# A change to a kernel

A Trainium2 kernel in Tile for eight cores. Each change is traced through the code before it is run; then its result is given, and at the end why.

## The inputs

From the reference program:

~~~python
kernel_name = 'mk_adaln_d1_jaxref_r8_7c14a1'
~~~

The reference program's inputs, by name, type and shape, before any split over the cores:

~~~text
L0_attn_x: bfloat16 [8, 512, 128]
L0_attn_A: bfloat16 [64, 64]
L0_attn_Bw: bfloat16 [64, 128]
L0_attn_Bb: bfloat16 [64]
L0_attn_Cw: bfloat16 [128, 64]
L0_attn_Cb: bfloat16 [128]
L0_attn_Dw: bfloat16 [128, 128]
L0_attn_Db: bfloat16 [128]
L0_attn_W_ih: bfloat16 [384, 128]
L0_attn_b_ih: bfloat16 [384]
L0_attn_W_hh: bfloat16 [384, 128]
L0_attn_b_hh: bfloat16 [384]
L0_attn_proj_w: bfloat16 [128, 128]
L0_attn_proj_b: bfloat16 [128]
L0_attn_gate_w: bfloat16 [2, 128]
L0_attn_gate_b: bfloat16 [2]
L0_ffn_gate_w: bfloat16 [8, 128]
L0_ffn_w1: bfloat16 [8, 128, 512]
L0_ffn_b1: bfloat16 [8, 512]
L0_ffn_w2: bfloat16 [8, 512, 128]
L0_ffn_b2: bfloat16 [8, 128]
L0_c: bfloat16 [8, 128]
L0_wmod: bfloat16 [128, 768]
~~~

## The kernel

This version passes the check below.

~~~python
from contextlib import ExitStack
from concourse import mybir
import concourse.bass as bass
from concourse.masks import make_identity
F32 = mybir.dt.float32
BF = mybir.dt.bfloat16
F16 = mybir.dt.float16
I32 = mybir.dt.int32
AF = mybir.ActivationFunctionType
ALU = mybir.AluOpType
AX = mybir.AxisListType
ET = mybir.EngineType
CORES = ("core_a", "core_b", "hbm")
T = 512
D = 128
NG = 13
WU = 64
C = 8
NJ = 32
TOL_G = 2.0 ** -5
TOL_S = 2.0 ** -4
def input_shard_spec():
    return {"L0_attn_x": (CORES, None, None), "L0_c": (CORES, None)}
def kernel(tc, ins, outs):
    nc = tc.nc
    out = outs[0]
    g = lambda n: ins["L0_attn_" + n]
    te, ve, se, gp, sy = nc.tensor, nc.vector, nc.scalar, nc.gpsimd, nc.sync
    with ExitStack() as ctx:
        cp = ctx.enter_context(tc.tile_pool(name="const", bufs=1))
        wk = ctx.enter_context(tc.tile_pool(name="work", bufs=2))
        pp = ctx.enter_context(tc.tile_pool(name="psum", bufs=1, space=bass.MemoryType.PSUM))
        def bank(tag, shape, dt=F32):
            return pp.tile(shape, dt, name=tag, tag=tag)
        def toks(i, off=0):
            lo = off + 256 * (i // 2) + i % 2
            return slice(lo, lo + 255, 2)
        def load(eng, name, shape, src):
            t = cp.tile(shape, BF, name=name)
            dst = t[:].rearrange("p (a b) d -> p a (b d)", b=2) if name == "x" else t[:]
            eng.dma_start(out=dst, in_=src)
            return t
        order = tc.manual_schedule(engines={ET.PE, ET.Activation, ET.DVE, ET.Pool})
        order.__enter__()
        zer = cp.tile([128, 4, 128], F16, name="zer")
        ve.memset(zer[:], 0.0)
        eps = cp.tile([128, 1], F32, name="eps")
        ve.memset(eps[:], 1e-5)
        x = load(sy, "x", [128, 4, D], ins["L0_attn_x"][0].rearrange("(a p b) d -> p a b d", p=128, b=2).rearrange("p a b d -> p a (b d)"))
        wmod = load(gp, "wmod", [128, 768], ins["L0_wmod"][:, :])
        wih = load(se, "wih", [128, 3, D], g("W_ih")[:, :].rearrange("(c p) d -> p c d", p=128))
        ccol = load(sy, "ccol", [128, 1], ins["L0_c"][0].unsqueeze(1))
        se.preload_act_table_set("natural_log_exp_and_others")
        whh = load(se, "whh", [128, 3, D], g("W_hh")[:, :].rearrange("(c p) d -> p c d", p=128))
        bih = load(sy, "bih", [1, 384], g("b_ih")[:].unsqueeze(0))
        bhh = load(sy, "bhh", [1, 384], g("b_hh")[:].unsqueeze(0))
        sBw = load(sy, "sBw", [64, D], g("Bw")[:, :])
        sA = load(sy, "sA", [64, 2, 64], g("A")[:, :].unsqueeze(1).to_broadcast([64, 2, 64]))
        bbr = load(sy, "bbr", [1, 2, 64], g("Bb")[:].unsqueeze(0).unsqueeze(0).to_broadcast([1, 2, 64]))
        idb = cp.tile([128, 128], BF, name="idb")
        make_identity(nc, idb[:])
        sDw = load(sy, "sDw", [128, D], g("Dw")[:, :])
        sPw = load(sy, "sPw", [128, D], g("proj_w")[:, :])
        sCw = load(sy, "sCw", [128, 2, 64], g("Cw")[:, :].unsqueeze(1).to_broadcast([128, 2, 64]))
        sgw = load(sy, "sgw", [2, D], g("gate_w")[:, :])
        cbr = load(sy, "cbr", [1, D], g("Cb")[:].unsqueeze(0))
        dbr = load(sy, "dbr", [1, D], g("Db")[:].unsqueeze(0))
        pbr = load(sy, "pbr", [1, D], g("proj_b")[:].unsqueeze(0))
        gbr = load(sy, "gbr", [1, 2], g("gate_b")[:].unsqueeze(0))
        fgw = load(sy, "fgw", [8, D], ins["L0_ffn_gate_w"][:, :])
        b1r = load(sy, "b1r", [32, D], ins["L0_ffn_b1"][:, :].rearrange("e (c p) -> (e c) p", p=128))
        b2r = load(sy, "b2r", [8, D], ins["L0_ffn_b2"][:, :])
        w2 = load(sy, "w2", [128, 32, D], ins["L0_ffn_w2"][:, :, :].rearrange("e (c p) h -> p (e c) h", p=128))
        w1 = load(sy, "w1", [128, 8, 512], ins["L0_ffn_w1"][:, :, :].rearrange("e h f -> h e f"))
        ones = cp.tile([1, D], BF, name="ones")
        gp.memset(ones[:], 1.0)
        idh = cp.tile([128, 128], F16, name="idh")
        gp.tensor_copy(idh[:], idb[:])
        atb = cp.tile([128, 128], BF, name="atb")
        gp.memset(atb[:], 0.0)
        bxp = cp.tile([128, WU + 256], F16, name="bxp")
        gp.memset(bxp[0:64, 0:WU], 0.0)
        G = [cp.tile([128, T + 2], F16, name=f"G{i}") for i in range(2)]
        for t_ in G:
            gp.memset(t_[:, 0:2], 0.0)
        GL = G[(NG - 1) % 2]
        INJ = cp.tile([128, 4, 4, 128], F16, name="INJ")
        nw = cp.tile([128, 192], F16, name="nw")
        idf = cp.tile([128, 128], F32, name="idf")
        w8 = cp.tile([128, 8], F32, name="w8")
        oneb = cp.tile([128, 1], BF, name="oneb")
        nid = nw[:, 64:192]
        gp.memset(nw[:], 0.0)
        gp.tensor_scalar(nid, idh[:], -1.0, None, ALU.mult)
        gp.tensor_copy(idf[:], idb[:])
        for e in range(8):
            gp.memset(w8[:, e:e + 1], float(8 - e))
        gp.memset(oneb[:], 1.0)
        hT = cp.tile([128, T], F16, name="hT")
        wihT = cp.tile([128, 3, D], BF, name="wihT")
        whhT = cp.tile([128, 3, D], BF, name="whhT")
        bwT = cp.tile([128, 64], BF, name="bwT")
        oW = cp.tile([128, 3, D], F16, name="oW")
        cwT, dwT, pwT = oW[:, 0, :], oW[:, 1, :], oW[:, 2, :]
        gwT = cp.tile([128, 2], BF, name="gwT")
        fb_ = cp.tile([128, 40], F32, name="fb_")
        fgT, b1T = fb_[:, 0:8], fb_[:, 8:40]
        modc = cp.tile([128, 4], F32, name="modc")
        bcol = cp.tile([128, 5], F32, name="bcol")
        gab = cp.tile([128, 2, D], F32, name="gab")
        gaB, gbB = gab[:, 0, :], gab[:, 1, :]
        gx = cp.tile([128, 4, 2], F32, name="gx")
        ybr = cp.tile([1, 2, D], F16, name="ybr")
        w2g = cp.tile([128, 32, D], BF, name="w2g")
        b2g = cp.tile([8, D], F16, name="b2g")
        S = cp.tile([128, 256], F16, name="S")
        Sw = cp.tile([128, NJ], F16, name="Sw")
        Shi = cp.tile([128, 256], BF, name="Shi")
        Slo = cp.tile([128, 256], BF, name="Slo")
        st = cp.tile([128, 4, 6], F32, name="st")
        mv = cp.tile([128, 4, 2], F32, name="mv")
        sd = cp.tile([128, 4], F32, name="sd")
        rs = cp.tile([128, 4], F32, name="rs")
        xn = cp.tile([128, 4, D], F16, name="xn")
        csb = cp.tile([128, 128], F16, name="csb")
        cc_ = cp.tile([128, 3], F32, name="cc_")
        def keep_clock(n):
            warm = bank("X3", [128, 512])
            for _ in range(n):
                te.matmul(warm[:], zer[:, 0, :], zer[:].rearrange("p a b -> p (a b)"), start=True, stop=True)
        keep_clock(8)
        wtp = bank("ZA", [128, 3, D], BF)
        for k in range(3):
            te.transpose(wtp[:, k, :], wih[:, k, :], idb[:])
        for i in range(4):
            ve.bn_stats(st[:, i, :], x[:, i, :])
        ve.tensor_scalar(cc_[:, 0:1], ccol[:], -80.0, None, ALU.max)
        for i in range(4):
            ve.bn_aggr(mv[:, i, :], st[:, i, :])
        se.activation(cc_[:, 1:2], cc_[:, 0:1], AF.Exp, scale=-1.0)
        se.activation(sd[:], mv[:, :, 1], AF.Ln, bias=eps[:])
        ve.tensor_scalar(cc_[:, 1:2], cc_[:, 1:2], 1.0, None, ALU.add)
        ve.reciprocal(cc_[:, 2:3], cc_[:, 1:2])
        ve.tensor_scalar(csb[:], ccol[:].to_broadcast([128, 128]), cc_[:, 2:3], None, ALU.mult)
        se.activation(rs[:], sd[:], AF.Exp, scale=-0.5)
        se.copy(wihT[:], wtp[:])
        se.preload_act_table_set("silu_and_others")
        keep_clock(4)
        mcp = bank("X0", [128, 16])
        xtp = bank("ZB", [128, T], F16)
        for k, j in enumerate((1, 0, 4, 3)):
            te.matmul(mcp[:, k:k + 1], wmod[:, j * D:(j + 1) * D], csb[:, 0:1], start=True, stop=True)
        for i in range(4):
            ve.tensor_scalar(xn[:, i, :], x[:, i, :], mv[:, i, 0:1], rs[:, i:i + 1], ALU.subtract, ALU.mult)
            te.transpose(xtp[:, i * D:(i + 1) * D], xn[:, i, :], idh[:])
        ve.tensor_copy(modc[:], mcp[:, 0:4])
        ve.tensor_scalar(modc[:, 0:4:2], mcp[:, 0:4:2], 1.0, None, ALU.add)
        mcq = bank("X1", [128, 16])
        for k in range(3):
            te.matmul(mcq[:, k:k + 1], bih[:, k * D:(k + 1) * D], ones[:, 0:1], start=True, stop=k == 2)
            if k < 2:
                te.matmul(mcq[:, k:k + 1], bhh[:, k * D:(k + 1) * D], ones[:, 0:1], start=False, stop=True)
        te.matmul(mcq[:, 3:4], bhh[:, 256:384], ones[:, 0:1], start=True, stop=True)
        te.matmul(mcq[:, 4:5], bbr[:].rearrange("o a b -> o (a b)"), ones[:, 0:1], start=True, stop=True)
        stp = bank("s1", [128, 128], BF)
        te.transpose(stp[:, 64:128], sBw[:], idb[0:64, 0:64])
        te.transpose(stp[:, 0:64], sA[:].rearrange("m a k -> m (a k)"), idb[0:64, 0:64])
        ile = lambda ap: ap.rearrange("d (q p) -> d p q", q=2)
        two = lambda ap: ap.rearrange("d (p q) -> d p q", q=2)
        ve.tensor_scalar(two(hT[:, 0:256]), ile(xtp[:, 0:256]), modc[:, 0:1], modc[:, 1:2], ALU.mult, ALU.add)
        se.activation(two(hT[:, 256:512]), ile(xtp[:, 256:512]), AF.Identity, bias=modc[:, 1:2], scale=modc[:, 0:1])
        ve.tensor_copy(bcol[:], mcq[:, 0:5])
        ve.tensor_scalar(bcol[:, 3:4], mcq[:, 3:4], 0.5, None, ALU.mult)
        ve.tensor_copy(bwT[:], stp[:, 64:128])
        def gate_in(h, k, tag):
            ip = bank(tag, [128, 256])
            te.matmul(ip[:], wihT[:, k, :], hT[:, 256 * h:256 * h + 256], start=True, stop=True)
            dst = INJ[:, 2 * h:2 * h + 2, k + 1, :]
            src = ip[:].rearrange("p (s t) -> p s t", s=2)
            if k == 1:
                ve.tensor_scalar(dst, src, bcol[:, k:k + 1], None, ALU.add)
            else:
                se.activation(dst, src, AF.Identity, bias=bcol[:, k:k + 1])
        gate_in(0, 0, "X1")
        gate_in(0, 1, "X2")
        bp = bank("s0", [128, WU + 256])
        te.matmul(bp[0:64, 0:256], bwT[:], hT[:, 0:256], start=True, stop=True)
        te.matmul(bp[64:128, :], bwT[:], hT[:, 256 - WU:512], start=True, stop=True)
        ve.tensor_scalar(bxp[64:128, :], bp[64:128, :], bcol[64:128, 4:5], None, ALU.add)
        se.activation(bxp[0:64, WU:], bp[0:64, 0:256], AF.Identity, bias=bcol[0:64, 4:5])
        gate_in(0, 2, "X3")
        ve.tensor_scalar(INJ[:, :, 0, :], zer[:], bcol[:, 3:4], None, ALU.add)
        ve.tensor_copy(atb[0:64, 0:64], stp[0:64, 0:64])
        ve.tensor_copy(atb[64:128, 64:128], stp[64:128, 0:64])
        wtq = bank("ZA", [128, 3, D], BF)
        for k in range(3):
            te.transpose(wtq[:, k, :], whh[:, k, :], idb[:])
        gate_in(1, 0, "X0")
        gate_in(1, 1, "X1")
        gate_in(1, 2, "X2")
        ve.tensor_copy(whhT[:, 0:2, :], wtq[:, 0:2, :])
        ve.tensor_scalar(whhT[:, 2, :], wtq[:, 2, :], 0.5, None, ALU.mult)
        order.__exit__(None, None, None)
        order = tc.manual_schedule(engines={ET.DVE, ET.Pool})
        order.__enter__()
        state = [None]
        step_no = [-WU]
        live = {}
        def ssm_pe():
            s = step_no[0]
            if s >= C:
                return
            p = bank(f"s{s % 2}", [128, NJ])
            i0 = WU + s
            te.matmul(p[:], idh[:], bxp[:, i0:i0 + 8 * (NJ - 1) + 1:8], start=True, stop=state[0] is None)
            if state[0] is not None:
                te.matmul(p[:], atb[:], state[0], start=False, stop=True)
            live["p"] = p
        def ssm_act():
            s = step_no[0]
            if s >= C:
                return
            step_no[0] += 1
            if s >= 0:
                o = S[:, s:s + 8 * (NJ - 1) + 1:8]
            elif s == -1:
                o = Sw[:]
            else:
                o = wk.tile([128, NJ], F16, name="ss")[:]
            se.activation(o, live["p"][:], AF.Silu)
            state[0] = o
        X = {}
        Z = [bank(z_, [128, 4, 128]) for z_ in ("ZA", "ZB")]
        U = {}
        NU = 4 * NG
        zt = [[cp.tile([128, 130], F16, name=f"z{j}_{q}") for q in range(2)] for j in range(4)]
        for j in range(4):
            for q in range(2):
                gp.memset(zt[j][q][:, 0:2], 0.0)
        def unit(u):
            if u not in U:
                j = u % 4
                U[u] = {q: wk.tile([128, 128], F16, name=f"{q}{j}")[:] for q in ("tr", "tz", "zc", "pm", "nn")}
                U[u]["z"] = zt[j][(u // 4) % 2]
            return U[u]
        def zr(u, q):
            return Z[(u + 1 + q) % 2][:, 2 * ((u % 4) // 2) + q, :]
        def pe_inj(u):
            if 4 <= u < NU:
                if u % 4 not in X:
                    X[u % 4] = bank(f"X{u % 4}", [128, 2, 128])
                te.matmul(X[u % 4][:], idh[:], INJ[:, u % 4, 0:2, :], start=True, stop=False, skip_group_check=True)
        def pe_w(u):
            if 4 <= u < NU:
                k, j = u // 4, u % 4
                hp = G[(k - 1) % 2][:, 128 * j + 1:128 * j + 129]
                te.matmul(X[j][:, 1, :], whhT[:, 0, :], hp, start=False, stop=False, skip_group_check=True)
                te.matmul(X[j][:, 0, :], whhT[:, 2, :], hp, start=False, stop=True, skip_group_check=True)
        def pe_wz(u):
            if 4 <= u < NU:
                k, j = u // 4, u % 4
                hp = G[(k - 1) % 2][:, 128 * j + 1:128 * j + 129]
                te.matmul(zr(u, 0), idh[:], INJ[:, j, 2, :], start=True, stop=False, skip_group_check=True)
                te.matmul(zr(u, 0), whhT[:, 1, :], hp, start=False, stop=True, skip_group_check=True)
        def act_r(u):
            if u < NU:
                j, t_ = u % 4, unit(u)
                se.activation(t_["tr"], X[j][:, 1, :] if u >= 4 else INJ[:, j, 1, :], AF.Tanh, scale=0.5)
        def act_z(u):
            if u < NU:
                j, t_ = u % 4, unit(u)
                se.activation(t_["tz"], zr(u, 0) if u >= 4 else INJ[:, j, 2, :], AF.Tanh, scale=0.5)
        def pool_z(u):
            if u < NU:
                t_ = unit(u)
                gp.tensor_scalar(t_["zc"], t_["tz"], -0.5, 0.5, ALU.mult, ALU.add)
                gp.tensor_scalar(t_["z"][:, 2:130], t_["tz"], 0.5, 0.5, ALU.mult, ALU.add)
        def dve_pm(u):
            if u < NU:
                j, t_ = u % 4, unit(u)
                ve.scalar_tensor_tensor(t_["pm"], t_["tr"], 1.0, X[j][:, 0, :] if u >= 4 else INJ[:, j, 0, :], ALU.add, ALU.mult)
        def pe_pm(u):
            if u < NU:
                te.matmul(zr(u, 1), idh[:], INJ[:, u % 4, 3, :], start=True, stop=False, skip_group_check=True)
                te.matmul(zr(u, 1), idh[:], unit(u)["pm"], start=False, stop=True, skip_group_check=True)
        def act_n(u):
            if u < NU:
                se.activation(unit(u)["nn"], zr(u, 1), AF.Tanh)
        def dve_b(u):
            if 0 <= u:
                t_, lo = unit(u), 128 * (u % 4)
                ve.tensor_tensor(G[(u // 4) % 2][:, lo + 2:lo + 130], t_["zc"], t_["nn"], ALU.mult)
        def dve_scan(u):
            if 0 <= u:
                g_ = G[(u // 4) % 2][:, 128 * (u % 4) + 1:128 * (u % 4) + 130]
                ve.tensor_tensor_scan(g_, unit(u)["z"][:, 1:130], g_, 0.0, ALU.mult, ALU.add)
        extra = {}
        def later(n, f):
            extra.setdefault(n, []).append(f)
        ab = cp.tile([128, 256], F32, name="ab")
        sg = cp.tile([128, 256], F32, name="sg")
        gt = cp.tile([128, 4, 2], F32, name="gt")
        cd = cp.tile([1, D], F32, name="cd")
        mbp = bank("X3", [128, 256])
        te.matmul(mbp[:, 0:128], csb[:], wmod[:, 256:384], start=True, stop=True)
        te.matmul(mbp[:, 128:256], csb[:], wmod[:, 640:768], start=True, stop=True)
        tw = bank("X2", [128, 512], BF)
        te.transpose(tw[:, 384:386], sgw[:], idb[0:2, 0:2])
        te.transpose(tw[:, 0:128], sCw[:].rearrange("f a s -> f (a s)"), idb[:])
        te.transpose(tw[:, 128:256], sDw[:], idb[:])
        te.transpose(tw[:, 256:384], sPw[:], idb[:])
        te.transpose(tw[:, 386:394], fgw[:], idb[0:8, 0:8])
        te.transpose(tw[:, 394:426], b1r[:], idb[0:32, 0:32])
        def prep_gate():
            p = bank("X3", [128, 4, 2])
            for i in range(4):
                te.matmul(p[:, i, :], hT[:, toks(i)], gwT[:], start=True, stop=False)
                te.matmul(p[:, i, :], ones[:], gbr[:], start=False, stop=True)
            se.activation(gt[:], p[:], AF.Tanh, scale=0.5)
        def prep(n):
            if n == -2:
                ve.tensor_scalar(ab[:], mbp[:], -1.0, 0.25, ALU.mult, ALU.max)
                ve.tensor_copy(gwT[:], tw[:, 384:386])
            elif n == -1:
                ve.tensor_tensor(ab[:], mbp[:], ab[:], ALU.max)
                ve.tensor_scalar(sg[:], mbp[:], 0.0, 2.0, ALU.is_ge, ALU.mult)
                prep_gate()
            elif n == 0:
                ve.scalar_tensor_tensor(gab[:].rearrange("p a d -> p (a d)"), sg[:], -1.0, ab[:], ALU.add, ALU.mult)
            elif n == 1:
                ve.tensor_tensor(oW[:], tw[:, 0:384].rearrange("p (a d) -> p a d", a=3),
                                 gab[:, 0:1, :].to_broadcast([128, 3, D]), ALU.mult)
                ve.tensor_copy(fb_[:], tw[:, 386:426])
            elif n == 8:
                ve.tensor_scalar(gx[:], gt[:], 0.5, 0.5, ALU.mult, ALU.add)
                ve.tensor_tensor(cd[:], cbr[:], dbr[:], ALU.add)
            elif n == 12:
                ve.tensor_tensor(ybr[:, 0, :], cd[:], gab[0:1, 0, :], ALU.mult)
            elif n == 16:
                ve.tensor_tensor(ybr[:, 1, :], pbr[:], gab[0:1, 0, :], ALU.mult)
            elif n == 20:
                ve.tensor_tensor(b2g[:], b2r[:], gab[0:8, 1, :], ALU.mult)
        def split_s():
            gp.tensor_copy(Shi[:], S[:])
            gp.tensor_tensor(Slo[:], S[:], Shi[:], ALU.subtract)
        okt = cp.tile([128, 3], F32, name="okt")
        okb = cp.tile([128, 3], BF, name="okb")
        junk = cp.tile([128, 256], F16, name="junk")
        def seams():
            dsp = bank("s1", [128, NJ])
            te.matmul(dsp[:], idh[:], Sw[:], start=True, stop=False, skip_group_check=True)
            te.matmul(dsp[:, 1:NJ], nid, S[:, 7:8 * (NJ - 1):8], start=False, stop=False, skip_group_check=True)
            te.matmul(dsp[:, 0:1], nw[:, 0:128], S[:, 255:256], start=False, stop=True, skip_group_check=True)
            se.activation(junk[:, 0:NJ], dsp[:], AF.Square, scale=1.0 / TOL_S, accum_out=okt[:, 2:3])
        def change(h):
            a_, b_ = G[(NG - 2) % 2], G[(NG - 1) % 2]
            p = live.setdefault("chg", None) or bank("s0", [128, T])
            live["chg"] = p
            sl = slice(2 + 256 * h, 258 + 256 * h)
            te.matmul(p[:, 256 * h:256 * h + 256], idh[:], a_[:, sl], start=True, stop=False, skip_group_check=True)
            te.matmul(p[:, 256 * h:256 * h + 256], nid, b_[:, sl], start=False, stop=True, skip_group_check=True)
        def measure():
            for h in range(2):
                se.activation(junk[:], live["chg"][:, 256 * h:256 * h + 256], AF.Square, scale=1.0 / TOL_G, accum_out=okt[:, h:h + 1])
        for u in range(3):
            act_r(u)
            act_z(u)
            pool_z(u)
        for n in range(-2, NU):
            dve_b(n)
            dve_pm(n + 2)
            pe_pm(n + 2)
            if n >= 0:
                act_r(n + 3)
            if "second" in live:
                live.pop("second")
                ssm_act()
            ssm_pe()
            pe_wz(n + 3)
            if n + 5 >= 8:
                pe_inj(n + 5)
            act_n(n + 2)
            ssm_act()
            if n >= 0:
                act_z(n + 3)
                pool_z(n + 3)
            prep(n)
            dve_scan(n)
            if n < 4:
                pe_inj(n + 4)
            pe_w(n + 4)
            if n % 3 == 1 or n < 4:
                ssm_pe()
                live["second"] = True
            for f in extra.get(n, []):
                f()
            if step_no[0] == C and "second" not in live:
                step_no[0] += 1
                split_s()
                seams()
            if n == 4 * (NG - 1) - 1:
                change(0)
                change(1)
                measure()
        assert step_no[0] > C
        ve.tensor_scalar(okb[:], okt[:], 1.0, None, ALU.is_le)
        for e in range(8):
            gp.tensor_tensor(w2g[:, 4 * e:4 * e + 4, :], w2[:, 4 * e:4 * e + 4, :],
                             gbB.unsqueeze(1).to_broadcast([128, 4, D]), ALU.mult)
        order.__exit__(None, None, None)
        tot = bank("s1", [1, 1])
        for q in range(3):
            te.matmul(tot[:], okb[:, q:q + 1], oneb[:], start=q == 0, stop=q == 2)
        flag = cp.tile([1, 1], I32, name="flag")
        se.preload_act_table_set("natural_log_exp_and_others")
        se.copy(flag[:], tot[:])
        fr = nc.values_load(flag[0:1, 0:1], min_val=0, max_val=384)
        with tc.If(fr < 384):
            fb = cp
            bxf = fb.tile([64, T], F32, name="bxf")
            pb = bank("s0", [64, T])
            te.matmul(pb[:], bwT[:], hT[:], start=True, stop=True)
            ve.tensor_scalar(bxf[:], pb[:], bcol[0:64, 4:5], None, ALU.add)
            atf = fb.tile([64, 64], F32, name="atf")
            ve.tensor_copy(atf[:], atb[0:64, 0:64])
            wf = fb.tile([128, 3, D], F32, name="wf")
            ve.tensor_copy(wf[:], whhT[:])
            IC = fb.tile([128, 4, T], F16, name="IC")
            for q in range(4):
                ve.tensor_copy(IC[:, q, :].rearrange("p (s t) -> p s t", s=4), INJ[:, :, q, :])
            hs = fb.tile([64, 1], F32, name="hs")
            ve.memset(hs[:], 0.0)
            hr = fb.tile([128, 1], F32, name="hr")
            ve.memset(hr[:], 0.0)
            Sf = fb.tile([64, T], F32, name="Sf")
            with tc.For_i(0, T) as t:
                at = bass.ds(t, 1)
                cin = fb.tile([128, 4], F32, name="cin")
                ve.tensor_copy(cin[:], IC[:, :, at].rearrange("p a o -> p (a o)"))
                bx1 = fb.tile([64, 1], F32, name="bx1")
                ve.tensor_copy(bx1[:], bxf[:, at])
                pu = bank("s1", [64, 1])
                te.matmul(pu[:], atf[:], hs[:], start=True, stop=True)
                pg = bank("X0", [128, 4])
                for k in range(3):
                    te.matmul(pg[:, k:k + 1], wf[:, k, :], hr[:], start=True, stop=True)
                se.activation(hs[:], pu[:], AF.Silu, bias=bx1[:])
                ve.tensor_copy(Sf[:, at], hs[:])
                pre = fb.tile([128, 3], F32, name="pre")
                ve.tensor_tensor(pre[:, 0:1], pg[:, 0:1], cin[:, 1:2], ALU.add)
                ve.tensor_tensor(pre[:, 1:2], pg[:, 1:2], cin[:, 2:3], ALU.add)
                ve.tensor_tensor(pre[:, 2:3], pg[:, 2:3], cin[:, 0:1], ALU.add)
                tg = fb.tile([128, 2], F32, name="tg")
                se.activation(tg[:], pre[:, 0:2], AF.Tanh, scale=0.5)
                nv = fb.tile([128, 1], F32, name="nv")
                ve.scalar_tensor_tensor(nv[:], tg[:, 0:1], 1.0, pre[:, 2:3], ALU.add, ALU.mult)
                nt = fb.tile([128, 1], F32, name="nt")
                se.activation(nt[:], nv[:], AF.Tanh, bias=cin[:, 3:4])
                zz = fb.tile([128, 1], F32, name="zz")
                ve.tensor_scalar(zz[:], tg[:, 1:2], 0.5, 0.5, ALU.mult, ALU.add)
                df = fb.tile([128, 1], F32, name="df")
                ve.tensor_tensor(df[:], hr[:], nt[:], ALU.subtract)
                ve.scalar_tensor_tensor(hr[:], df[:], zz[:], nt[:], ALU.mult, ALU.add)
                ve.tensor_copy(GL[:, bass.ds(t + 2, 1)], hr[:])
            fhi = fb.tile([64, T], BF, name="fhi")
            ve.tensor_copy(fhi[:], Sf[:])
            flo = fb.tile([64, T], BF, name="flo")
            ve.tensor_tensor(flo[:], Sf[:], fhi[:], ALU.subtract)
            for o, i_ in ((Shi, fhi), (Slo, flo)):
                ve.tensor_copy(o[0:64, :], i_[:, 0:256])
                sy.dma_start(out=o[64:128, :], in_=i_[:, 256:512])
        x1 = cp.tile([128, 4, D], F32, name="x1")
        xn2 = cp.tile([128, 4, D], F32, name="xn2")
        h2f = cp.tile([128, T], F32, name="h2f")
        h2b = cp.tile([128, T], BF, name="h2b")
        selw = cp.tile([128, 4, 8], F32, name="selw")
        sel16 = cp.tile([128, 4, 8], F16, name="sel16")
        acc = cp.tile([128, 4, D], F32, name="acc")
        mine = cp.tile([128, 4, D], BF, name="mine")
        every = [cp.tile([128, 8, 256], BF, name=f"every{q}") for q in range(2)]
        y1 = [bank("ZA", [128, 2, D]), bank("X3", [128, 2, D])]
        y2 = bank("ZB", [128, 4, D])
        for q in range(2):
            te.matmul(y1[q][:], ones[:], ybr[:, 0:1, :].to_broadcast([1, 2, D]), start=True, stop=False, skip_group_check=True)
        te.matmul(y2[:], ones[:], ybr[:, 1:2, :].to_broadcast([1, 4, D]), start=True, stop=False, skip_group_check=True)
        s2 = cp.tile([128, 4, 6], F32, name="s2")
        m2 = cp.tile([128, 4, 2], F32, name="m2")
        d2 = cp.tile([128, 4], F32, name="d2")
        r2 = cp.tile([128, 4], F32, name="r2")
        for i in range(4):
            hf = i // 2
            rows = slice(64 * hf, 64 * hf + 64)
            te.matmul(y1[i // 2][:, i % 2, :], hT[:, toks(i)], dwT, start=False, stop=False, skip_group_check=True)
            te.matmul(y1[i // 2][:, i % 2, :], Shi[rows, i % 2:256:2], oW[rows, 0, :], start=False, stop=False, skip_group_check=True)
            te.matmul(y1[i // 2][:, i % 2, :], Slo[rows, i % 2:256:2], oW[rows, 0, :], start=False, stop=True, skip_group_check=True)
        t1s = cp.tile([128, 4, D], F32, name="t1s")
        for i in range(4):
            ve.scalar_tensor_tensor(t1s[:, i, :], y1[i // 2][:, i % 2, :], gx[:, i, 0:1], x[:, i, :], ALU.mult, ALU.add)
        for i in range(4):
            te.matmul(y2[:, i, :], GL[:, toks(i, 2)], pwT, start=False, stop=True, skip_group_check=True)
        h2p = [bank("X0", [128, 256]), bank("X1", [128, 256])]
        for hf in range(2):
            for i in (2 * hf, 2 * hf + 1):
                ve.scalar_tensor_tensor(x1[:, i, :], y2[:, i, :], gx[:, i, 1:2], t1s[:, i, :], ALU.mult, ALU.add)
                ve.bn_stats(s2[:, i, :], x1[:, i, :])
                ve.bn_aggr(m2[:, i, :], s2[:, i, :])
            hh = slice(2 * hf, 2 * hf + 2)
            se.activation(d2[:, hh], m2[:, hh, 1], AF.Ln, bias=eps[:])
            se.activation(r2[:, hh], d2[:, hh], AF.Exp, scale=-0.5)
            for q, i in enumerate((2 * hf, 2 * hf + 1)):
                ve.tensor_scalar(xn2[:, i, :], x1[:, i, :], m2[:, i, 0:1], r2[:, i:i + 1], ALU.subtract, ALU.mult)
                te.transpose(h2p[hf][:, q * D:(q + 1) * D], xn2[:, i, :], idf[:])
            sl = slice(hf * 256, hf * 256 + 256)
            se.activation(h2b[:, sl], h2p[hf][:], AF.Identity, bias=modc[:, 3:4], scale=modc[:, 2:3])
            ve.tensor_scalar(h2f[:, sl], h2p[hf][:], modc[:, 2:3], modc[:, 3:4], ALU.mult, ALU.add)
        def gating(hf):
            hh = slice(2 * hf, 2 * hf + 2)
            t8 = lambda nm: cp.tile([128, 2, 8], F32, name=f"{nm}{hf}")
            t1_ = lambda nm: cp.tile([128, 2], F32, name=f"{nm}{hf}")
            bc = lambda v: v[:].unsqueeze(2).to_broadcast([128, 2, 8])
            lp = bank("X3", [128, 2, 8])
            for q in range(2):
                i = 2 * hf + q
                te.matmul(lp[:, q, :], h2f[:, i * D:(i + 1) * D], fgT, start=True, stop=True)
            mx, sm, ew, em = (t1_(q) for q in ("mx", "sm", "ew", "em"))
            dl, ex, eq, oh = (t8(q) for q in ("dl", "ex", "eq", "oh"))
            ve.tensor_reduce(mx[:], lp[:], AX.X, ALU.max)
            ve.tensor_tensor(dl[:], lp[:], bc(mx), ALU.subtract)
            se.activation(ex[:], dl[:], AF.Exp)
            ve.scalar_tensor_tensor(eq[:], dl[:], 0.0, w8[:].unsqueeze(1).to_broadcast([128, 2, 8]), ALU.is_ge, ALU.mult)
            ve.tensor_reduce(em[:], eq[:], AX.X, ALU.max)
            ve.tensor_tensor(oh[:], eq[:], bc(em), ALU.is_equal)
            ve.tensor_reduce(sm[:], ex[:], AX.X, ALU.add)
            ve.reciprocal(ew[:], sm[:])
            ve.tensor_tensor(selw[:, hh, :], oh[:], bc(ew), ALU.mult)
            gp.tensor_copy(sel16[:, hh, :], selw[:, hh, :])
            swp = bank("X3", [8, 256], F16)
            for q in range(2):
                te.transpose(swp[:, q * D:(q + 1) * D], sel16[:, 2 * hf + q, :], idh[:])
            swT = cp.tile([8, 256], F16, name=f"swT{hf}")
            ve.tensor_copy(swT[:], swp[:])
            b2p = bank("X3", [128, 2, D])
            for q in range(2):
                te.matmul(b2p[:, q, :], swT[:, q * D:(q + 1) * D], b2g[:], start=True, stop=True)
            ve.tensor_tensor(acc[:, hh, :], b2p[:], x1[:, hh, :], ALU.add)
        nev = [0]
        def expert(hf, e):
            sl = slice(hf * 256, hf * 256 + 256)
            hid = wk.tile([128, 4, 256], BF, name="hid", bufs=3)
            for c in range(4):
                u = bank(("X0", "X1", "X2", "s0", "s1")[nev[0] % 5], [128, 256])
                te.matmul(u[:], w1[:, e, c * D:(c + 1) * D], h2b[:, sl], start=True, stop=True)
                col = b1T[:, 4 * e + c:4 * e + c + 1]
                if nev[0] % 3 == 2:
                    ve.tensor_scalar(hid[:, c, :], u[:], col, 0.0, ALU.add, ALU.max)
                else:
                    se.activation(hid[:, c, :], u[:], AF.Relu, bias=col)
                nev[0] += 1
            o = bank(("ZA", "ZB")[e % 2], [128, 2, D])
            for q in range(2):
                i = 2 * hf + q
                for c in range(4):
                    te.matmul(o[:, q, :], hid[:, c, q * D:(q + 1) * D], w2g[:, 4 * e + c, :], start=c == 0, stop=c == 3)
                dst = mine if e == 7 else acc
                ve.scalar_tensor_tensor(dst[:, i, :], o[:, q, :], selw[:, i, e:e + 1], acc[:, i, :], ALU.mult, ALU.add)
        for hf in range(2):
            gating(hf)
            for e in range(8):
                expert(hf, e)
            with tc.collective(replica_groups=[list(range(8))], shared_outs=[every[hf][:]], sems=1) as cc:
                (recv,) = cc.sems
                cc.remote_dma_broadcast_einops(every[hf][:], mine[:, 2 * hf:2 * hf + 2, :].rearrange("p n d -> p (n d)"),
                                               remote_sem=recv, repeat="R p f -> S p R f")
                cc.wait_inc(recv, 16, acquire=[every[hf][:]])
            sy.dma_start(out=out[:, hf * 256:hf * 256 + 256, :].rearrange("r (p n) d -> p r (n d)", p=128),
                         in_=every[hf][:])
~~~

## The check

Each version is built for the chip and then run in the instruction-level simulator with its race detector on. The run must end, and the outputs must be finite and agree with the reference within bounds. A version can fail by a data race, a semaphore race, a deadlock, NaN or inf, wrong values, a read of memory that it has not written, or a refusal by the build. The simulator fills memory that was never written with NaN and refuses most reads of bytes that still belong to an earlier tile. Tile gives a tile its slot at its first write; tiles of one tag take their slots in the order in which the code first writes them, while other ready work may be reordered; a deadlock over slots is found when the kernel is built.

## Change 1, to the kernel above

~~~diff
--- before.py
+++ after.py
@@ -312,10 +312,10 @@
         te.transpose(tw[:, 386:394], fgw[:], idb[0:8, 0:8])
         te.transpose(tw[:, 394:426], b1r[:], idb[0:32, 0:32])
         def prep_gate():
-            p = bank("X3", [128, 4, 2])
+            p = bank("s0", [128, 4, 2])
+            te.matmul(p[:], ones[:], gbr[:].unsqueeze(1).to_broadcast([1, 4, 2]), start=True, stop=False, skip_group_check=True)
             for i in range(4):
-                te.matmul(p[:, i, :], hT[:, toks(i)], gwT[:], start=True, stop=False)
-                te.matmul(p[:, i, :], ones[:], gbr[:], start=False, stop=True)
+                te.matmul(p[:, i, :], hT[:, toks(i)], gwT[:], start=False, stop=True, skip_group_check=True)
             se.activation(gt[:], p[:], AF.Tanh, scale=0.5)
         def prep(n):
             if n == -2:
@@ -324,7 +324,6 @@
             elif n == -1:
                 ve.tensor_tensor(ab[:], mbp[:], ab[:], ALU.max)
                 ve.tensor_scalar(sg[:], mbp[:], 0.0, 2.0, ALU.is_ge, ALU.mult)
-                prep_gate()
             elif n == 0:
                 ve.scalar_tensor_tensor(gab[:].rearrange("p a d -> p (a d)"), sg[:], -1.0, ab[:], ALU.add, ALU.mult)
             elif n == 1:
@@ -332,14 +331,17 @@
                                  gab[:, 0:1, :].to_broadcast([128, 3, D]), ALU.mult)
                 ve.tensor_copy(fb_[:], tw[:, 386:426])
             elif n == 8:
-                ve.tensor_scalar(gx[:], gt[:], 0.5, 0.5, ALU.mult, ALU.add)
                 ve.tensor_tensor(cd[:], cbr[:], dbr[:], ALU.add)
             elif n == 12:
                 ve.tensor_tensor(ybr[:, 0, :], cd[:], gab[0:1, 0, :], ALU.mult)
             elif n == 16:
                 ve.tensor_tensor(ybr[:, 1, :], pbr[:], gab[0:1, 0, :], ALU.mult)
+            elif n == 18:
+                prep_gate()
             elif n == 20:
                 ve.tensor_tensor(b2g[:], b2r[:], gab[0:8, 1, :], ALU.mult)
+            elif n == 24:
+                ve.tensor_scalar(gx[:], gt[:], 0.5, 0.5, ALU.mult, ALU.add)
         def split_s():
             gp.tensor_copy(Shi[:], S[:])
             gp.tensor_tensor(Slo[:], S[:], Shi[:], ALU.subtract)
~~~

### Trace

1. The hunks, in order.
   - Hunk 1, `prep_gate`: pool tag `"X3"` becomes `"s0"`. One bias matmul with `start=True` now writes all of `p[:]` (`[128, 4, 2]` F32, 32 bytes per partition) from `gbr` broadcast to `[1, 4, 2]`. The four `hT`/`gwT` matmuls become `start=False, stop=True`.
   - Hunk 2: the call at `n == -1` goes.
   - Hunk 3: `gx` leaves `n == 8`; `prep_gate()` is called at `n == 18`; `gx` is written at `n == 24`. Buffers touched: `gt`, `gx`, bank `s0`.

2. Operands of the bias matmul. `ones` is `[1, 128]` BF, so K=1 and M=128. `gbr[:].unsqueeze(1)` turns `[1, 2]` into `[1, 1, 2]`, and the broadcast makes it `[1, 4, 2]` with step 0 over the 4. The moving side has 8 columns and the output has 8 fp32 columns, inside one bank. Only a source repeats, and its partitions still come from dim 0. Writers: `gbr` by its `load`, `ones` by `gp.memset(ones[:], 1.0)`, both before the loop. Legal and written.

3. Does the accumulation give the old sum? The Trainium skill's PSUM page says that `first_mm` clears the bits over the whole 2 KiB bank on the written quadrants, overwrites its outputs and sets their bits; a later matmul without it adds where the bit is set. The bias sets columns 0 to 7 on all 128 partitions. For i=0, columns 0:2 receive `hT[:, toks(0)]` against `gwT`; i=1 adds to 2:4; i=3 adds to 6:8. Every column gets one bias and one product, as before.

4. Can a product run before the bias matmul, now that PE is outside `tc.manual_schedule(engines={ET.DVE, ET.Pool})`? Each `p[:, i, :]` overlaps the full `p[:]` written first, so Tile records a write-after-write dependency from the bias to each product. The four products are disjoint and none has `start=True`, so their mutual order does not matter. The Tanh reads all of `p[:]` and depends on all five.

5. Is `s0` in use by the recurrence at `n == 18`? Steps start at -64. Trips -2 to 3 issue two each (12). Trips 4 to 18 issue 15 plus second ones at 4, 7, 10, 13 and 16 (5). Through trip 18 that is 32 steps, so the last issued is s=-33, on `s1`. The previous `s0` tile is s=-34, and the next is s=-32 at trip 19.

6. Is any `live["p"]` still unread when `prep(18)` is traced? In trip 18 the order is `ssm_pe()`, `ssm_act()`, then `prep(n)`. A second step sits in `live` only between the end of a trip and the next trip's `live.pop("second")`; trip 16's was consumed in trip 17. So s=-34 has its Silu reader traced before the gate tile, and s=-33 as well. The local `p` in `prep_gate` does not overwrite `live["p"]`. No tile is displaced before its read.

7. Does the gate tile harm step -32? That step's first matmul has `start=True`, with `stop=state[0] is None`, so bits left by the gate are cleared. Its slot waits for the gate's only reader, `se.activation(gt[:], p[:], AF.Tanh, scale=0.5)`. PE writes and the ACT read are ordered by Tile through the tile and its release.

8. A slot cycle? The gate tile waits for the Silu of s=-34, which needs `idh`, `bxp`, `atb` and earlier state, none from a later DVE instruction. The gate products need `hT` and `gwT`; `gwT` is copied by DVE at `n == -2`. Step -32 waits for the Tanh, which needs only those products. On the fixed DVE queue, `gx` at trip 24 waits for `gt`, whose chain needs no DVE work after trip -2. Every edge goes back in code order; no cycle.

9. The vacated `X3`. `mbp` is read by DVE at `n == -2` and `n == -1`. The next `X3` tile is `X[3]`, first written by `pe_inj(7)` at `n == 3`, after those readers. Removing the intermediate tile removes no wait this pair needs, since the release of `mbp` depends on its readers.

10. Late consumers and tables. `gx` is first read in the `t1s` operations after the loop, while trip 24 is below `NU` = 52. `elif n == 18` and `elif n == 24` collide with no other branch. The Tanh still lies between `silu_and_others` and the later logarithm load, beside the loop's other Tanh calls, and DVE trip 24 needs it. `change` takes `s0` only at trip 47, long after.

11. The riskiest new access is the gate tile in `s0` between s=-34 and s=-32. It closes with `ssm_act()` preceding `prep(n)` and the `start=True` of the next step. Nothing found leads to a failure; the forecast is a pass.

Verdict before the run: it passes the check (chance of passing: 92 in 100).

### Result

The version passed the check.

## Why change 1 passed

A near version read memory that it had not written, or went out of bounds:

~~~text
concourse.bass_interp.WorkerFailure: Worker process crashed during simulation: 1 (exit code 1), 2 (exit code 1), 3 (exit code 1), 4 (exit code 1), 5 (exit code 1), 6 (exit code 1), 7 (exit code 1), 8 (exit code 1)
Worker 1 raised RuntimeError: Attempt to read data for sbuf tensor cd_338 (id: 79) accessed memory that's uninitialized
(The other workers' errors are in this exception's `raised`, and on stderr.)
~~~

From that version to this one:

~~~diff
--- before.py
+++ after.py
@@ -331,8 +331,5 @@
                                  gab[:, 0:1, :].to_broadcast([128, 3, D]), ALU.mult)
                 ve.tensor_copy(fb_[:], tw[:, 386:426])
-            elif n == 18:
-                prep_gate()
-            elif n == 24:
-                ve.tensor_scalar(gx[:], gt[:], 0.5, 0.5, ALU.mult, ALU.add)
+            elif n == 8:
                 ve.tensor_tensor(cd[:], cbr[:], dbr[:], ALU.add)
             elif n == 12:
@@ -340,6 +337,10 @@
             elif n == 16:
                 ve.tensor_tensor(ybr[:, 1, :], pbr[:], gab[0:1, 0, :], ALU.mult)
+            elif n == 18:
+                prep_gate()
             elif n == 20:
                 ve.tensor_tensor(b2g[:], b2r[:], gab[0:8, 1, :], ALU.mult)
+            elif n == 24:
+                ve.tensor_scalar(gx[:], gt[:], 0.5, 0.5, ALU.mult, ALU.add)
         def split_s():
             gp.tensor_copy(Shi[:], S[:])
~~~

The easiest place to break was the `n == 8` arm, which held two statements of which only `gx` had to move. This version keeps `ve.tensor_tensor(cd[:], cbr[:], dbr[:], ALU.add)` at trip 8. The read `ve.tensor_tensor(ybr[:, 0, :], cd[:], gab[0:1, 0, :], ALU.mult)` comes at trip 12, and DVE is under `tc.manual_schedule(engines={ET.DVE, ET.Pool})`, so the write comes first in code order.

In the near version the `elif n == 8` line is gone and the `cd` add sits below `elif n == 24`. Trip 12 then reads `cd` twelve trips before its only writer. The message names that tile: "sbuf tensor cd_338 ... uninitialized". The rule is the check's, shown by the message: for a read like this one, a DVE operand in SBUF, the bytes must be written before they are read.

The moved gate is sound as well. Step -34 in `s0` has its Silu traced in trip 17, and the gate is traced in trip 18. Step -32 opens `s0` again in trip 19 with `start=True`. One bias matmul with `start=True` covers all eight columns and the four products add to it, as the PSUM page's `first_mm` rule requires. `gx` at trip 24 precedes its reads in the `t1s` loop.

On a chip. No chip run of this version is shown, and a pass in the simulator leaves that open.

The trace in hindsight. The forecast was right. Steps 3 to 8 decided it for the gate: 32 recurrence steps are issued through trip 18, the last is -33 on `s1`, and the neighbours in `s0` are -34 and -32, all of which recount. Step 1 records only "`gx` leaves `n == 8`" and step 10 looks at late consumers of `gx`; neither follows the statement left behind, `cd`, to its read at trip 12, which is where the near version broke. The result settles, for the build and the simulator only, the slot cycle asked about in step 8 and the reuse of `s0`.

To carry over. When statements move between the arms of a per-trip schedule, check for each statement moved or left in a touched arm that its trip still precedes the first trip that reads its output, here `cd` at 8 before 12.
